# A change to a kernel

A Trainium2 kernel in raw Bass. Each change is traced through the code before it is run; then its result is given, and at the end why.

## The inputs

From the reference program:

~~~python
kernel_name = 'mk_prb_d2_jaxref_r8_9d579f'
~~~

The reference program's inputs, by name, type and shape:

~~~text
L0_attn_x: float32 [16, 512, 128]
L0_attn_ln1_g: float32 [128]
L0_attn_ln1_b: float32 [128]
L0_attn_Wq: float32 [128, 1024]
L0_attn_bq: float32 [1024]
L0_attn_Wk: float32 [128, 1024]
L0_attn_bk: float32 [1024]
L0_attn_Wv: float32 [128, 1024]
L0_attn_bv: float32 [1024]
L0_attn_Wg: float32 [128, 1024]
L0_attn_bg: float32 [1024]
L0_attn_decay_logit: float32 [16]
L0_attn_Wo: float32 [1024, 128]
L0_attn_bo: float32 [128]
L0_attn_ln2_g: float32 [128]
L0_attn_ln2_b: float32 [128]
L0_attn_W1: float32 [128, 512]
L0_attn_b1: float32 [512]
L0_attn_W2: float32 [512, 128]
L0_attn_b2: float32 [128]
L0_ffn_w1_w: float32 [512, 128]
L0_ffn_w1_s: float32 [512]
L0_ffn_w2_w: float32 [512, 128]
L0_ffn_w2_s: float32 [512]
L0_ffn_h1_w: float32 [512, 512]
L0_ffn_h1_s: float32 [512]
L0_ffn_h2_w: float32 [512, 512]
L0_ffn_h2_s: float32 [512]
L0_ffn_w3_w: float32 [128, 512]
L0_ffn_w3_s: float32 [128]
L1_attn_Wq: float32 [128, 128]
L1_attn_Wk: float32 [128, 128]
L1_attn_Wv: float32 [128, 256]
L1_attn_Wg: float32 [128, 256]
L1_attn_gk_w1: float32 [128, 16]
L1_attn_gk_w2: float32 [16, 128]
L1_attn_gk_b2: float32 [128]
L1_attn_g_norm_w: float32 [64]
L1_attn_Wo: float32 [256, 128]
L1_ffn_Wq: float32 [128, 128]
L1_ffn_bq: float32 [128]
L1_ffn_Wk: float32 [128, 128]
L1_ffn_bk: float32 [128]
L1_ffn_Wv: float32 [128, 128]
L1_ffn_bv: float32 [128]
L1_ffn_Wo: float32 [128, 128]
L1_ffn_bo: float32 [128]
L1_ffn_router_w: float32 [128, 1]
L1_ffn_router_b: float32 [1]
L1_ffn_W1: float32 [4, 128, 512]
L1_ffn_b1: float32 [4, 512]
L1_ffn_W2: float32 [4, 512, 128]
L1_ffn_b2: float32 [4, 128]
L1_ffn_ln1_g: float32 [128]
L1_ffn_ln1_b: float32 [128]
L1_ffn_ln2_g: float32 [128]
L1_ffn_ln2_b: float32 [128]
~~~

## The kernel

This version passes the check below. Parts that the changes do not touch are left out, as marked.

~~~python
from contextlib import ExitStack
import concourse.bass as bass
from concourse import mybir
P = 128
BATCH, SEQ = 16, 512
TILES = SEQ // P
EPS = 1e-5
BANK = 512
F32 = mybir.dt.float32
F32R = mybir.dt.float32r
I32 = mybir.dt.int32
ALU = mybir.AluOpType
# ... lines 13 to 16 left out
HID = 512 // P
# ... lines 18 to 30 left out
def prepare_weights(nc, name, raw_dram, split_hi, split_lo, chunks, bias_products=None, psum_bias=None, by_dim=(), base=0):
    widest = max(n for _, n, _ in chunks)
    with ExitStack() as ctx:
        raw = [ctx.enter_context(nc.sbuf_tensor(f"{name}_raw{i}", [P, widest * P], F32)) for i in range(2)]
        loaded = [ctx.enter_context(nc.semaphore(f"{name}_loaded{i}")) for i in range(2)]
        multiplied = ctx.enter_context(nc.semaphore(f"{name}_multiplied"))
        scaled = ctx.enter_context(nc.semaphore(f"{name}_scaled"))
        hi_done = ctx.enter_context(nc.semaphore(f"{name}_hi_done"))
        lo_done = ctx.enter_context(nc.semaphore(f"{name}_lo_done"))
# ... lines 40 to 66 left out
        def _(dve):
            for i, (first, n, _) in enumerate(chunks):
                w = raw[i % 2][:, 0:n * P]
                at = slice((first - base) * P, (first - base + n) * P)
# ... lines 71 to 85 left out
PREP_ROUNDS, PREP_PER_ROUND = 3, 4
# ... lines 87 to 121 left out
    _, kind, i = step
    if kind in ("v", "k", "g", "q", "h1", "w1"):
# ... lines 124 to 127 left out
def layer0_sequences(nc, psum, w_hi, w_lo, w_plain, col, bias, half_bias, decay, rows, ident, s1_half, s12_half, minus_half, eps,
                     d_x, d_x1, d_g1, d_sorted, prep_chunks, table_parts):
    with ExitStack() as ctx:
        def sb(name, shape, dt=F32):
            return ctx.enter_context(nc.sbuf_tensor("a_" + name, shape, dt))
        S = {}
        def sems(*names):
            for n in names:
                S[n] = ctx.enter_context(nc.semaphore("a_" + n))
        def cut(t):
            return slice(t * P, (t + 1) * P)
# ... lines 139 to 149 left out
        x1 = sb("x1", [P, TILES, P])
# ... lines 151 to 187 left out
        def bank(u):
            return psum[:, bank_of[u], :]
        sems("x_in", "xr_in", "x1_out", "g1_out", "pad_set", "pad_out", "prep_in", "prep_hi", "prep_lo", "prep_out", "table_out")
        sems("P_filled", "M_filled", "T_filled", "wo_done")
        sems("gate_t", "h0_hi", "v", "t", "g1", "hT_hi", "ga", "xT_hi", "yT_hi")
        sems("stats", "mv", "xn", "xT_lo", "yT_lo", "gate_w", "h0", "h0_lo", "kv", "scan", "u", "outs", "g1_lo", "x2", "stats2",
             "mv2", "hn", "hT_lo", "x1")
        sems("rs_step", "rs", "xnb", "xb2", "rs2_step", "rs2", "acc")
        FREE = {"xT": ("xT_lo", 1, 1), "yT": ("yT_lo", 1, 1), "hT": ("hT_lo", 1, 1), "w2": ("x1", 1, 1)}
# ... lines 197 to 204 left out
        def live(r):
            return [step for step in order if 0 <= r + L_OF[step[0]] < (PREP_ROUNDS if step[0] == "W" else BATCH)]
        def chunk(n):
            src, dst, by_dim = prep_chunks[n]
# ... lines 209 to 214 left out
            return src, dst, x, hi, lo, width
        x_rows = d_x.rearrange("a (t p) d -> a p t d", p=P)
        x1_rows = d_x1.rearrange("a (t p) d -> a p t d", p=P)
        pad_rows = d_sorted[0:EXPERTS * CAP, :].rearrange("(a n p) w -> a p n w", p=P, a=BATCH)
        block = ctx.enter_context(nc.Block())
        def run(eng, rounds):
            for r in range(-1, 3):
                rounds(0, r, live(r))
            with eng.Fori(3, BATCH - 1) as b:
                rounds(b, 0, order)
            for r in range(BATCH - 1, BATCH + 2):
                rounds(0, r, live(r))
        @block.sync
        def _(sp):
            def rounds(base, add, now):
# ... lines 230 to 234 left out
                for stage, kind, i in now:
                    if stage == "W":
                        if not isinstance(base, int):
# ... lines 238 to 252 stand in the diff
                        sp.wait_ge(S["xn"], upto(stage, 1, 0))
                        sp.dma_start(xin[:, :, :], seq(x_rows, stage)).then_inc(S["x_in"], 16)
                    elif kind == "xr_ld":
                        sp.wait_ge(S["acc"], upto(stage, 1, 0))
                        sp.dma_start(xr[:, :, :], seq(x_rows, stage)).then_inc(S["xr_in"], 16)
                    elif kind == "g1_st":
                        sp.wait_ge(S["g1_lo"], upto(stage, HID, HID))
                        for part, src in enumerate((g1_hi, g1_lo)):
                            sp.dma_start(seq(d_g1[part], stage), src[:, :, :].bitcast(F32)).then_inc(S["g1_out"], 16)
                    elif kind == "x1":
                        sp.wait_ge(S["x1"], upto(stage, 1, 1))
                        sp.dma_start(seq(x1_rows, stage), x1[:, :, :]).then_inc(S["x1_out"], 16)
# ... lines 265 to 268 left out
            sp.wait_ge(S["x1_out"], 16 * BATCH)
            sp.wait_ge(S["g1_out"], 32 * BATCH)
            sp.wait_ge(S["pad_out"], 16 * (BATCH + 1))
            sp.wait_ge(S["prep_out"], 16 * len(prep_chunks))
            sp.wait_ge(S["table_out"], 16 * len(table_parts))
        @block.tensor
        def _(pe):
            def rounds(base, add, now):
                looped = not isinstance(base, int)
                def upto(stage, per, k, back=0):
                    return counted(base, per, (add - back + L_OF[stage]) * per + k)
                def take(u):
                    here = [x for step in now for x in layer0_uses(step)]
                    here = here[:here.index(u)]
                    for back in range(3):
                        if back:
                            if not looped and add - back < -1:
                                return
                            here = [x for step in (order if looped else live(add - back)) for x in layer0_uses(step)]
# ... lines 288 to 292 left out
                def product(out, w_blocks, x_hi, x_lo):
                    last = 3 * len(w_blocks) - 1
                    n = 0
                    for k, w in enumerate(w_blocks):
# ... lines 297 to 300 left out
                def turned(u, src):
                    for t in range(TILES):
                        mm = nc.tensor.transpose(bank(u)[:, cut(t)], src[:, t, :], ident[:, :])
# ... lines 304 to 423 left out
        def _(dve):
            nc.vector.memset(pad[:, :, :], 0.0).then_inc(S["pad_set"], 1)
            dve.wait_ge(S["pad_set"], 1)
            nc.vector.memset(pad[:, :, 2 * P:PAY], float(BATCH * SEQ)).then_inc(S["pad_set"], 1)
            def rounds(base, add, now):
# ... lines 429 to 433 left out
                def low(src, hi, dst, s):
                    nc.vector.tensor_tensor(dst, src, hi.bitcast(F32), ALU.subtract).then_inc(s, 1)
                for stage, kind, i in now:
# ... lines 437 to 523 left out
                    elif kind == "x1":
# ... lines 525 to 527 left out
                        nc.vector.tensor_tensor(x1[:, :, :], bank("w2").rearrange("p (t d) -> p t d", t=TILES), acc[:, :, :],
                                                ALU.add).then_inc(S["x1"], 1)
            run(dve, rounds)
        @block.gpsimd
        def _(pool):
            def rounds(base, add, now):
# ... lines 534 to 537 left out
                for stage, kind, i in now:
# ... lines 539 to 565 left out
                    elif kind == "hn":
                        pool.wait_ge(S["x1"], upto(stage, 1, 0))
# ... lines 568 to 573 left out
def layer0_program(nc, d_x, d_split, d_plain, d_cols, d_rows, d_ident, d_x1, d_g1, d_sorted, prep_chunks, table_parts):
    with ExitStack() as ctx:
        def sb(name, shape, dt=F32):
            return ctx.enter_context(nc.sbuf_tensor("a_" + name, shape, dt))
        def sem(name):
            return ctx.enter_context(nc.semaphore("a_" + name))
# ... lines 580 to 597 left out
        with ExitStack() as c1:
            consts_in = c1.enter_context(nc.semaphore("a_consts_in"))
            consts_done = c1.enter_context(nc.semaphore("a_consts_done"))
            tanh_done = c1.enter_context(nc.semaphore("a_tanh_done"))
            block = c1.enter_context(nc.Block())
            @block.sync
            def _(sp):
                sp.dma_start(cols[:, :], d_cols).then_inc(consts_in, 16)
# ... lines 606 to 630 left out
        with ExitStack() as c2:
            bias_done = c2.enter_context(nc.semaphore("a_bias_done"))
# ... lines 633 to 639 left out
        layer0_sequences(nc, psum, w_hi, w_lo, w_plain, col, bias, half_bias, decay, rows, ident, s1_half, s12_half, minus_half, eps,
                         d_x, d_x1, d_g1, d_sorted, prep_chunks, table_parts)
GH, GDK, GDV = 4, 32, 64
# ... lines 643 to 649 left out
B_GZ = B_W1
# ... lines 651 to 657 left out
B_AT = {n: sum(B_COLN[:i]) for i, n in enumerate(B_COLS)}
B_NCOL = sum(B_COLN)
R_BO, R_RW, R_G1, R_B1, R_G2, R_B2 = range(6)
SPLIT_ROWS = 3 * DH1
QK_ROWS = SPLIT_ROWS + 1
# ... lines 663 to 668 stand in the diff
    at = {p: [] for p in range(PAIRS)}
    def put(p, stage, kind, i=0):
        at[p].append((stage, kind, i))
    put(0, "C2", "xnb_ld")
    put(0, "B2", "mT", 1)
    put(0, "A1", "gz")
    put(1, "C2", "pv", STEPS - 1)
    put(1, "A1", "gzexp")
    put(2, "C2", "ao", HPG - 1)
    put(2, "A1", "gzln")
# ... lines 679 to 681 left out
    put(3, "A1", "vg", 0)
    put(3, "A1r", "r1_st")
    put(4, "C2", "aoT", HPG - 1)
    put(4, "A1", "gz2")
    put(4, "B2", "m_st", 1)
    put(5, "A1", "vg", 2)
    put(5, "A1", "x1r_ld")
    put(6, "C2", "aT")
    put(7, "A1", "eexp")
    put(8, "C2", "mwo")
    put(9, "A1", "gqk")
    put(10, "C2", "norm1")
    put(11, "A1", "mv")
    put(12, "A1", "kT")
    put(12, "A0", "front")
    put(13, "A1", "U")
    put(13, "C2", "xr")
    put(20, "C2", "keys", 0)
# ... lines 700 to 707 stand in the diff
    put(15, "A1", "A", 2)
    put(16, "A0", "xT")
    put(17, "A0", "xTlo")
# ... lines 711 to 714 left out
    put(18, "F", "x1p_ld")
# ... lines 716 to 718 left out
    put(20, "A1", "vcopy", 0)
    put(21, "A0", "Bld", 0)
    put(21, "F", "gelu")
    put(21, "A1", "tanh")
    put(21, "A1", "O", 0)
    put(21, "A1", "O", 1)
# ... lines 725 to 738 stand in the diff
    put(31, "A1", "r1b")
# ... lines 740 to 745 stand in the diff
    for p in range(PAIRS):
        order += [("C", "score", p), ("B", "max", p)]
        if p >= 3 and p % 2 and p != 23:
# ... lines 749 to 755 left out
        order += at[p]
    return order
ATTN_USES = {"xT": ["xT"], "gz": ["gz"], "gqk": ["gq", "gk"], "mqk": ["mq", "mk"], "kT": ["kT"], "U": ["U"],
             "gwo": ["gwo"], "mv": ["mv"], "aT": ["aT"], "mwo": ["mwo"], "rank": ["rank"]}
def ffn_uses(step):
    _, kind, i = step
    if kind == "h2" and i % 2 == 0:
        return [f"h2{i // 2}"]
    return ["w3"] if kind == "w3" and i == 0 else []
def all_uses(step):
    return attention_uses(step) + ffn_uses(step)
def attention_uses(step):
    _, kind, i = step
    if kind in ("vg", "A"):
        return [f"{kind}{i}", f"{kind}{i + 1}"]
    if kind in ("O", "oT", "mT", "aoT"):
        return [f"{kind}{i}"]
# ... lines 773 to 779 stand in the diff
        S = {}
        def sems(*names):
            for n in names:
                S[n] = ctx.enter_context(nc.semaphore("c_" + n))
        def w_block(w, i, n=1):
            return w[:, i * P:(i + n) * P]
        def cut(t):
            return slice(t * P, (t + 1) * P)
        x1 = sb("x1", [P, TILES, P])
        g1_hi = sb("g1_hi", [P, HID, SEQ], F32R)
        g1_lo = sb("g1_lo", [P, HID, SEQ], F32R)
        h2g = sb("h2g", [P, HID, SEQ])
# ... lines 792 to 817 left out
        gate = sb("gate", [P, TILES, GH * GDV])
# ... lines 819 to 853 left out
        slot = sb("slot", [P, TILES])
# ... lines 855 to 860 left out
        def bank(u):
            return psum[:, bank_of[u], :]
# ... lines 863 to 868 left out
        sems("x1", "stats0", "mv0", "xn", "xT_lo", "qk_lo", "z_min", "logsig", "cum", "mid", "qkg", "gate", "u_tmp", "states", "a_ready", "number", "keys", "mask", "ahead", "spot", "slot", "place",
             "o_ms", "o_n", "r1", "row_max", "den", "attn", "x2", "stats1", "mv1", "xh")
        sems("rs_step0", "rs0", "rs_step1", "rs1", "xnb", "h_scale", "h_blk", "vcopy", "o_rms", "o_g", "xg", "xf", "xr", "r1b")
        FREE = {"xT": ("xT_lo", 1, 1), "gq": ("qkg", 2, 1), "gk": ("qkg", 2, 2), "gz": ("z_min", 1, 1),
                "mq": ("qk_lo", 2, 1), "mk": ("qk_lo", 2, 2), "kT": ("kgT", 1, 1), "U": ("states", TILES - 1, TILES - 1),
                "O0": ("o_ready", 2, 1), "O1": ("o_ready", 2, 2), "oT0": ("o_f", 2, 1), "oT1": ("o_f", 2, 2),
                "gwo": ("r1", 1, 1), "mv": ("v_next", 1, 1), "mT0": ("m_neg", 2, 1), "mT1": ("m_neg", 2, 2),
                "aT": ("attn_f", 1, 1), "mwo": ("x2", 1, 1), "rank": ("place", 1, 1)}
        FREE |= {f"vg{t}": ("gate_raw", TILES, t + 1) for t in range(TILES)}
        FREE |= {f"A{h}": ("a_ready", GH, h + 1) for h in range(GH)}
# ... lines 879 to 885 stand in the diff
        xnb_rows = d_xnb.rearrange("a (t p) d -> a p t d", p=P)
        r1_rows = d_r1.rearrange("a (t p) d -> a p t d", p=P)
        block = ctx.enter_context(nc.Block())
        def run(eng, rounds):
            for r in range(-4, 2):
                rounds(0, r, live(r))
            with eng.Fori(2, BATCH - 4) as b:
                rounds(b, 0, order)
            for r in range(BATCH - 4, BATCH + 1):
# ... lines 895 to 900 stand in the diff
                at = B_AT["bq"]
                for g in range(ROWG):
                    for j in range(HPG):
                        sp.dma_start(qk_bias[32 * g + j:32 * g + 32:HPG, :],
                                     d_cols[32 * g + DH1 * j:32 * g + DH1 * j + DH1, at:at + 2]).then_inc(b_loaded, 16)
            def rows_of_ones():
                sp.wait_ge(S["ones_set"], 1)
                for j in range(HPG):
                    for t in range(TILES):
# ... lines 910 to 915 stand in the diff
                def upto(stage, per, k):
                    return counted(base, per, (add + OUT_OF[stage]) * per + k)
                def seq(d, stage):
# ... lines 919 to 925 left out
                for stage, kind, i in now:
                    if kind == "g1_ld":
                        last = uses["F"].index(f"h2{HID - 1}") + 1
                        sp.wait_ge(S["F_filled"], upto(stage, len(uses["F"]), last - len(uses["F"])))
                        for part, dst in enumerate((g1_hi, g1_lo)):
                            sp.dma_start(dst[:, :, :].bitcast(F32), seq(d_g1[part], stage)).then_inc(S["g1_in"], 16)
                    elif kind == "x1p_ld":
                        sp.wait_ge(S["x1_out"], upto(stage, 16, 0))
                        sp.dma_start(x1[:, :, :], seq(x1_rows, stage)).then_inc(S["x1p_in"], 16)
                    elif kind == "x1":
                        sp.wait_ge(S["x1"], upto(stage, 1, 1))
                        sp.dma_start(seq(full_rows, stage), x1[:, :, :]).then_inc(S["x1_out"], 16)
# ... lines 938 to 954 left out
                    elif kind == "qk_st":
                        sp.wait_ge(S["qk_lo"], upto(stage, 2, 2))
                        for w, parts in enumerate(((qk_hi, qk_hi, qk_lo), (qk_hi, qk_lo, qk_hi))):
                            if w:
                                sp.wait_ge(S["max_filled"], upto(stage, PAIRS, -STEPS))
                            for g in reversed(range(ROWG)):
                                for c, src in enumerate(parts):
                                    sp.dma_start(stacked(stage, w, 32 * g + DH1 * c, DH1).rearrange("d j s -> (d j) s"),
                                                 src[32 * g:32 * g + 32, w, :].bitcast(F32)).then_inc(S["qk_st"], 16)
                    elif kind == "Bld":
# ... lines 965 to 968 left out
                        for w, dst in enumerate((bq, bk)):
                            for g in reversed(range(ROWG)):
                                src = stacked(stage, w, 32 * g, SPLIT_ROWS)[:, 2 * i:2 * i + 2, :]
                                sp.dma_start(dst[32 * g:32 * g + SPLIT_ROWS, 2 * i:2 * i + 2, :].bitcast(F32),
                                             src).then_inc(S[f"b_in{i}"], 16)
                    elif kind == "Cld":
                        sp.wait_ge(S["score_filled"], upto(stage, PAIRS, (i - 1) * STEPS))
                        for w, dst in enumerate((cq, ck)):
                            for g in reversed(range(ROWG)):
                                src = stacked(stage, w, 32 * g, SPLIT_ROWS)[:, 2 * i:2 * i + 2, :]
                                sp.dma_start(dst[32 * g:32 * g + SPLIT_ROWS, 2 * i:2 * i + 2, :].bitcast(F32),
# ... lines 980 to 986 left out
            sp.wait_ge(S["r1_out"], 16 * BATCH)
        @block.tensor
        def _(pe):
            def rounds(base, add, now):
                looped = not isinstance(base, int)
                def upto(stage, per, k, back=0):
                    return counted(base, per, (add - back + OUT_OF[stage]) * per + k)
                def take(u, known=""):
                    here = [x for step in now for x in all_uses(step)]
                    here = here[:here.index(u)]
                    for back in range(3):
                        if back:
                            if not looped and add - back < -4:
                                return
                            here = [x for step in (order if looped else live(add - back)) for x in all_uses(step)]
# ... lines 1002 to 1007 left out
                def product(out, w, x_hi, x_lo):
                    hi, lo = w_block(w_hi, w), w_block(w_lo, w)
# ... lines 1010 to 1012 left out
                def turned(out, w, width, t):
                    hi, lo = w_block(w_hi, w, width // P), w_block(w_lo, w, width // P)
                    nc.tensor.matmul(out, xT_hi[:, cut(t)], hi, start=True, stop=False)
                    nc.tensor.matmul(out, xT_hi[:, cut(t)], lo, start=False, stop=False)
                    return nc.tensor.matmul(out, xT_lo[:, cut(t)], hi, start=False, stop=True)
                for stage, kind, i in now:
                    filled = S.get(stage + "_filled")
                    if kind == "warm" and not looped:
                        if add > 0:
                            pe.wait_ge(S["x1"], BATCH)
                        for n in range(WARM):
# ... lines 1024 to 1029 stand in the diff
                            take(f"h2{c}")
                        for k in (i % 2 * 2, i % 2 * 2 + 1):
                            hi, lo = w_block(f_hi, HID * c + k), w_block(f_lo, HID * c + k)
                            nc.tensor.matmul(bank(f"h2{c}"), hi, g1_hi[:, k, :], start=(k == 0), stop=False)
                            nc.tensor.matmul(bank(f"h2{c}"), lo, g1_hi[:, k, :], start=False, stop=False)
                            mm = nc.tensor.matmul(bank(f"h2{c}"), hi, g1_lo[:, k, :], start=False, stop=(k == HID - 1))
                        if i % 2:
                            mm.then_inc(filled, 1)
                    elif kind == "w3":
# ... lines 1039 to 1049 stand in the diff
                        take("xT")
                        for t in range(TILES):
                            mm = nc.tensor.transpose(bank("xT")[:, cut(t)], xn[:, t, :], ident[:, :])
                        mm.then_inc(filled, 1)
                    elif kind in ("gz", "gqk", "mqk"):
                        if kind == "mqk":
                            if not looped:
                                pe.wait_ge(b_loaded, 16 * (2 + ROWG * HPG))
# ... lines 1058 to 1067 left out
                    elif kind == "mv":
                        take("mv")
                        for t in range(TILES):
                            mm = turned(bank("mv")[:, cut(t)], B_MV, P, t)
                        mm.then_inc(filled, 1)
                    elif kind == "kT":
                        pe.wait_ge(S["qkg"], upto(stage, 2, 2))
                        take("kT", "qkg")
                        for t in range(TILES):
                            mm = nc.tensor.transpose(bank("kT")[:, cut(t)], kg[:, cut(t)], ident[:, :])
# ... lines 1078 to 1088 left out
                    elif kind == "A":
                        for h in (i, i + 1):
                            take(f"A{h}")
                        for t in range(TILES):
                            for h in (i, i + 1):
                                g = slice(32 * h, 32 * h + 32)
                                mm = nc.tensor.matmul(bank(f"A{h}")[:, cut(t)], kg[g, cut(t)], qg[g, cut(t)],
# ... lines 1096 to 1098 left out
                    elif kind == "O":
# ... lines 1100 to 1104 left out
                        for t in (2 * i, 2 * i + 1):
                            at = (t % 2) * GH * GDV
                            if t:
                                nc.tensor.matmul(out[:, at:at + GH * GDV], qg[:, cut(t)], h_blk[:, t - 1, :],
                                                 start=True, stop=False, skip_group_check=True)
                            for h in range(GH):
                                mm = nc.tensor.matmul(out[:, at + h * GDV:at + (h + 1) * GDV], a_sb[:, h, cut(t)],
# ... lines 1112 to 1121 left out
                    elif kind == "gwo":
                        pe.wait_ge(S["o_f"], upto(stage, 2, 2))
                        take("gwo", "o_f")
                        for t in range(TILES):
                            for k in range(2):
                                mm = nc.tensor.matmul(bank("gwo")[:, cut(t)], o_f[:, k, cut(t)], w_block(w_plain, B_GWO + k),
                                                      start=(k == 0), stop=(k == 1))
                        mm.then_inc(filled, 1)
                    elif kind == "rank":
                        pe.wait_ge(S["ahead"], upto(stage, 3, 3))
                        take("rank")
                        out = bank("rank")
# ... lines 1134 to 1137 left out
                    elif kind == "max":
# ... lines 1139 to 1142 left out
                        for x in range(2):
                            r = slice(32 * (2 * g2 + x), 32 * (2 * g2 + x) + SPLIT_ROWS)
                            mm = nc.tensor.matmul(psum[:, MAX + x, :], bq[r, j, cut(t)], bk[r, j, :], start=True, stop=True)
                        mm.then_inc(S["max_filled"], 1)
                    elif kind == "mT":
                        pe.wait_ge(S["row_max"], upto(stage, PAIRS, STEPS * (i + 1)))
                        take(f"mT{i}")
                        for t in range(TILES):
                            mm = nc.tensor.transpose(bank(f"mT{i}")[0:8, cut(t)], row_max[:, t, 8 * i:8 * i + 8], ident[:, :])
                        mm.then_inc(filled, 1)
                    elif kind == "score":
# ... lines 1154 to 1160 left out
                        for x in range(2):
                            r = slice(32 * (2 * g2 + x), 32 * (2 * g2 + x) + QK_ROWS)
                            mm = nc.tensor.matmul(psum[:, SCORE + x, :], ck[r, j, cut(kb)], cq[r, j, :], start=True, stop=True)
# ... lines 1164 to 1176 left out
                    elif kind == "aoT":
                        pe.wait_ge(S["ao_ready"], upto(stage, HPG, i + 1))
                        take(f"aoT{i}")
                        for t in range(TILES):
                            mm = nc.tensor.transpose(bank(f"aoT{i}")[:, cut(t)], ao_sb[:, i % 2, cut(t)], ident[:, :])
                        mm.then_inc(filled, 1)
                    elif kind == "aT":
                        pe.wait_ge(S["attn"], upto(stage, HPG, HPG))
                        take("aT")
                        for t in range(TILES):
                            mm = nc.tensor.transpose(bank("aT")[:, cut(t)], attn[:, t, :], ident[:, :])
                        mm.then_inc(filled, 1)
                    elif kind == "mwo":
                        pe.wait_ge(S["attn_f"], upto(stage, 1, 1))
                        take("mwo")
                        for t in range(TILES):
# ... lines 1193 to 1199 stand in the diff
            def rounds(base, add, now):
                def upto(stage, per, k):
                    return counted(base, per, (add + OUT_OF[stage]) * per + k)
# ... lines 1203 to 1205 left out
                for stage, kind, i in now:
                    if kind == "h2" and i % 2:
                        c = i // 2
                        turn_on(f"h2{c}")
                        nc.scalar.copy(h2g[:, c, :], bank(f"h2{c}")).then_inc(S["g2_raw"], 1)
                    elif kind == "gelu":
                        act.wait_ge(S["g2_raw"], upto(stage, HID, HID))
                        for c in range(HID):
                            nc.scalar.activation(h2g[:, c, :], h2g[:, c, :], ACT.Gelu, scale=f_scale[:, c:c + 1]).then_inc(S["g2"], 1)
                    elif kind == "tanh":
# ... lines 1216 to 1218 left out
                        nc.scalar.activation(e_both[:, :, :, :].rearrange("p w t d -> p (w t d)"),
                                             gate[:, :, :].rearrange("p t d -> p (t d)"), ACT.Tanh, scale=0.5).then_inc(S["gate_t"], 1)
                        act.preload_act_table_set("natural_log_exp_and_others")
                    elif kind == "xT":
                        act.wait_ge(S["A1_filled"], upto(stage, len(uses["A1"]), uses["A1"].index("mv") + 1 - len(uses["A1"])))
# ... lines 1224 to 1235 left out
                    elif kind == "vg":
                        for t in (i, i + 1):
# ... lines 1238 to 1240 left out
                            nc.scalar.copy(gate[:, t, :], bank(f"vg{t}")[:, GH * GDV:]).then_inc(S["gate_raw"], 1)
                    elif kind == "eexp":
                        act.wait_ge(S["mid"], upto(stage, 1, 1))
                        act.wait_ge(S["h_blk"], upto(stage, 1, 0))
                        act.wait_ge(S["gate"], upto(stage, 1, 0))
# ... lines 1246 to 1249 left out
                    elif kind == "mqk":
                        if isinstance(base, int):
                            act.wait_ge(b_loaded, 16 * (2 + ROWG * HPG))
                        act.wait_ge(S["qk_st"], upto(stage, 384, 0))
                        for w, u in enumerate(("mq", "mk")):
# ... lines 1255 to 1260 left out
                    elif kind == "osquare":
                        act.wait_ge(S["o_ready"], upto(stage, 2, i + 1))
                        act.wait_ge(S["A1_filled"], upto(stage, len(uses["A1"]), uses["A1"].index("oT1") + 1 - len(uses["A1"])))
# ... lines 1264 to 1293 left out
        def _(dve):
# ... lines 1295 to 1306 left out
            def rounds(base, add, now):
# ... lines 1308 to 1327 left out
                for stage, kind, i in now:
                    if kind == "x1":
                        turn_on("w3")
                        dve.wait_ge(S["x1p_in"], upto(stage, 16, 16))
                        nc.vector.tensor_tensor(x1[:, :, :], bank("w3").rearrange("p (t d) -> p t d", t=TILES), x1[:, :, :],
                                                ALU.add).then_inc(S["x1"], 1)
                    elif kind == "front":
                        dve.wait_ge(S["x1"], upto(stage, 1, 1))
                        norm_stats(stage, 0, x1)
                    elif kind == "front2":
                        dve.wait_ge(S["xnb"], upto(stage, 1, 0))
                        norm_scale(stage, 0, x1, xn).then_inc(S["xn"], 1)
# ... lines 1340 to 1359 left out
                    elif kind == "gate":
                        dve.wait_ge(S["gate_t"], upto(stage, 1, 1))
                        g = gate[:, :, :].rearrange("p t d -> p (t d)")
                        nc.vector.scalar_tensor_tensor(out=g, in0=e_both[:, :, :, :].rearrange("p w t d -> p (w t d)"), scalar=1.0,
                                                       in1=g, op0=ALU.add, op1=ALU.mult).then_inc(S["gate"], 1)
# ... lines 1365 to 1372 left out
                    elif kind == "mqklo":
                        if isinstance(base, int):
                            dve.wait_ge(b_loaded, 16 * (2 + ROWG * HPG))
# ... lines 1376 to 1420 left out
                    elif kind == "max":
                        j, t, g2 = i // 8, i // 2 % TILES, 1 - i % 2
                        dve.wait_ge(S["max_filled"], upto(stage, PAIRS, i + 1))
                        at = 8 * (j // 2) + 4 * g2 + j % 2
# ... lines 1425 to 1445 left out
                    elif kind == "keys":
# ... lines 1447 to 1455 left out
                        at = 2 + 5 * (i - 1)
                        dve.wait_ge(S["keys"], upto(stage, 12, 2 + 4 * (i - 1)))
                        if i == 2:
                            nc.vector.tensor_scalar(keys[:, 5, :], keys[:, 4, :], 0.25, None, ALU.mult).then_inc(S["keys"], 1)
                            dve.wait_ge(S["keys"], upto(stage, 12, at))
                        nc.vector.tensor_copy(keys_i[:, i - 1, :], keys[:, src, :]).then_inc(S["keys"], 1)
                        dve.wait_ge(S["keys"], upto(stage, 12, at + 1))
                        nc.vector.tensor_copy(keys[:, f, :], keys_i[:, i - 1, :]).then_inc(S["keys"], 1)
                        dve.wait_ge(S["keys"], upto(stage, 12, at + 2))
                        nc.vector.tensor_tensor(keys[:, up, :], keys[:, f, :], keys[:, src, :], ALU.is_gt).then_inc(S["keys"], 1)
                        dve.wait_ge(S["keys"], upto(stage, 12, at + 3))
# ... lines 1467 to 1483 left out
                    elif kind == "slot":
# ... lines 1485 to 1492 left out
                        nc.vector.tensor_reduce(slot[:, :], spot[:, :, :].rearrange("p e t -> p t e"), AX.X, ALU.add).then_inc(S["slot"], 1)
                        dve.wait_ge(S["slot"], upto(stage, 2, 1))
                        nc.vector.tensor_copy(slot_i[:, :], slot[:, :]).then_inc(S["slot"], 1)
            run(dve, rounds)
        @block.gpsimd
        def _(pool):
            pool.wait_ge(S["set"], 11)
            def rounds(base, add, now):
# ... lines 1501 to 1510 left out
                for stage, kind, i in now:
# ... lines 1512 to 1539 left out
                    elif kind == "O3":
                        pool.wait_ge(S["o_n"], upto(stage, 1, 1))
                        pool.wait_ge(S["gate"], upto(stage, 1, 1))
                        nc.gpsimd.tensor_tensor(o_n[:, :, :], o_n[:, :, :], gate[:, :, :], ALU.mult).then_inc(S["o_g"], 1)
# ... lines 1544 to 1556 left out
                    elif kind == "scatter":
                        pool.wait_ge(S["r1_back"], upto(stage, 16, 16))
                        pool.wait_ge(S["number"], upto(stage, 1, 1))
                        pool.wait_ge(S["slot"], upto(stage, 2, 2))
# ... lines 1561 to 1565 left out
            pool.wait_ge(S["sorted"], 16 * TILES * BATCH)
# ... lines 1567 to 1571 left out
def experts(nc, psum, ident, rows, minus_half, eps, place, place0, d_sorted, d_table, d_out):
    with ExitStack() as ctx:
        def sb(name, shape, dt=F32):
            return ctx.enter_context(nc.sbuf_tensor("d_" + name, shape, dt))
        S = {}
        def sems(*names):
            for n in names:
                S[n] = ctx.enter_context(nc.semaphore("d_" + n))
        def cut(t):
            return slice(t * P, (t + 1) * P)
# ... lines 1582 to 1781 left out
        def _(pool):
# ... lines 1783 to 1789 left out
            for k in range(GROUPS):
# ... lines 1791 to 1794 left out
                for t in range(TILES):
                    nc.gpsimd.indirect_dma_start(out_rows, bass.IndirectOffsetOnAxis(ap=token[:, k % OB, t:t + 1], axis=0),
                                                 out_sb[:, k % OB, t, :], None, bounds_check=BATCH * SEQ - 1,
# ... lines 1798 to 1809 left out
def prepared(d_split, d_f, d_b, d_table):
    chunks = [(HANDED["split"][:, (A_H2 + HID * c) * P:(A_H2 + HID * c + HID) * P], d_f[:, :, HID * c * P:(HID * c + HID) * P], False)
              for c in range(HID)]
    for first, n in ((0, 4), (4, 2), (B_MQ, 2), (B_MV, 1)):
        chunks.append((d_split[:, first * P:(first + n) * P], d_b[:, :, first * P:(first + n) * P], first == B_MQ))
# ... lines 1815 to 1819 left out
def plain_parts(d_plain, d_cols, d_b2, d_table):
    parts = []
    for e in range(EXPERTS):
        parts.append((d_table[e, :, T_W2:T_W2 + HID * P], d_plain[:, (D_W2 + HID * e) * P:(D_W2 + HID * e + HID) * P]))
        parts.append((d_table[e, :, T_B1:T_B1 + HID], d_cols[:, B_AT["b1"] + HID * e:B_AT["b1"] + HID * e + HID]))
        parts.append((d_table[e, :, T_B2:T_B2 + P], d_b2[e:e + 1, :].to_broadcast([P, P])))
    return parts
def layer1(nc, d_x1, d_split, d_plain, d_cols, d_rows, d_ident, d_causal, d_gk, d_b2, d_qk, d_mrow, d_out):
    d_stack = nc.dram_tensor("stack_scratch", (BATCH, 2, P, HPG, SEQ), F32, kind="Internal").ap()
    d_g1 = nc.dram_tensor("g1_scratch", (2, BATCH, P, HID, SEQ), F32, kind="Internal").ap()
    d_f = nc.dram_tensor("f_split_scratch", (P, 2, HID * HID * P), F32, kind="Internal").ap()
    d_b = nc.dram_tensor("b_split_scratch", (P, 2, B_GZ * P), F32, kind="Internal").ap()
    d_full = nc.dram_tensor("x1_full_scratch", (BATCH, SEQ, P), F32, kind="Internal").ap()
    d_xnb = nc.dram_tensor("xnb_scratch", (BATCH, SEQ, P), F32, kind="Internal").ap()
    d_r1 = nc.dram_tensor("r1_scratch", (BATCH, SEQ, P), F32, kind="Internal").ap()
    d_sorted = nc.dram_tensor("sorted_scratch", (EXPERTS * CAP + SEQ, PAY), F32, kind="Internal").ap()
    d_table = nc.dram_tensor("expert_scratch", (EXPERTS, P, T_ROW), F32, kind="Internal").ap()
    layer0_program(nc, *(HANDED[n] for n in ("x", "split", "plain", "cols", "rows", "ident", "x1")), d_g1, d_sorted,
                   prepared(d_split, d_f, d_b, d_table), plain_parts(d_plain, d_cols, d_b2, d_table))
    clear_released(nc)
    with ExitStack() as ctx:
        def sb(name, shape, dt=F32):
            return ctx.enter_context(nc.sbuf_tensor("b_" + name, shape, dt))
# ... lines 1843 to 1851 left out
        place0 = sb("place0", [P, EXPERTS])
        place = sb("place", [P, EXPERTS])
        token0 = sb("token0", [P, TILES])
        bo_row = sb("bo_row", [P, P])
        minus_half = sb("minus_half", [P, HEADS1])
        eps = sb("eps", [P, TILES])
        psum = ctx.enter_context(nc.psum_tensor("b_psum", [P, 8, BANK], F32))
        f_loaded = ctx.enter_context(nc.semaphore("b_f_loaded"))
        b_loaded = ctx.enter_context(nc.semaphore("b_b_loaded"))
        c2 = ctx.enter_context(ExitStack())
        f_hi = c2.enter_context(nc.sbuf_tensor("b_f_hi", [P, HID * HID * P], F32R))
        f_lo = c2.enter_context(nc.sbuf_tensor("b_f_lo", [P, HID * HID * P], F32R))
        f_w3 = c2.enter_context(nc.sbuf_tensor("b_f_w3", [P, HID * P], F32))
        f_scale = c2.enter_context(nc.sbuf_tensor("b_f_scale", [P, HID], F32))
        def col(name, i=0):
            return cols[:, B_AT[name] + i:B_AT[name] + i + 1]
        def w_block(w, i, n=1):
            return w[:, i * P:(i + n) * P]
        with ExitStack() as c1:
# ... lines 1871 to 1875 left out
            w3_in = c1.enter_context(nc.semaphore("b_w3_in"))
            ins_done = c1.enter_context(nc.semaphore("b_consts_in"))
            set_done = c1.enter_context(nc.semaphore("b_set_done"))
            wide_done = c1.enter_context(nc.semaphore("b_wide_done"))
            mm_done = c1.enter_context(nc.semaphore("b_mm_done"))
            fold_done = c1.enter_context(nc.semaphore("b_fold_done"))
            block = c1.enter_context(nc.Block())
            @block.sync
            def _(sp):
                for dst, src in ((cols[:, :], d_cols), (rows[:, :, :], d_rows), (ident[:, :], d_ident),
                                 (causal[:, :], d_causal), (gk[:, :, :], d_gk),
                                 (w_plain[:, :], d_plain[:, D_MWO * P:])):
                    sp.dma_start(dst, src).then_inc(ins_done, 16)
# ... lines 1889 to 1896 stand in the diff
            def _(dve):
                nc.vector.memset(minus_half[:, :], -0.5).then_inc(set_done, 1)
                nc.vector.memset(eps[:, :], EPS).then_inc(set_done, 1)
                nc.vector.memset(one[:, :], 1.0).then_inc(wide_done, 1)
# ... lines 1901 to 1908 left out
                for k in range(GH * GDV // P):
                    w = w_block(w_plain, B_GWO + k)
                    nc.vector.tensor_scalar(w, w, col("g_norm", k), 0.5, ALU.mult, ALU.mult).then_inc(set_done, 1)
                dve.wait_ge(w3_in, 48)
                for k in range(HID):
                    nc.vector.tensor_tensor(w_block(f_w3, k), w_block(f_w3, k), w3_row[:, :], ALU.mult).then_inc(set_done, 1)
# ... lines 1915 to 1920 left out
                nc.vector.tensor_copy(w_block(w_hi, B_GZ), gz[:, :]).then_inc(fold_done, 1)
                dve.wait_ge(fold_done, 2)
                nc.vector.tensor_tensor(w_block(w_lo, B_GZ), gz[:, :], w_block(w_hi, B_GZ).bitcast(F32),
                                        ALU.subtract).then_inc(fold_done, 1)
            @block.tensor
            def _(pe):
                pe.wait_ge(wide_done, 2)
                nc.tensor.matmul(psum[:, 2, 0:1], causal[:, :], one[:, :], start=True, stop=True).then_inc(mm_done, 1)
                nc.tensor.matmul(psum[:, 0, 0:P], bv_wide[:, :], w_block(w_plain, B_MWO), start=True, stop=True).then_inc(mm_done, 1)
# ... lines 1930 to 1936 stand in the diff
    import numpy as np
    import concourse.bacc as _bacc
    from concourse.bass_utils import run_bass_kernel_spmd as _run
# ... lines 1940 to 1977 left out
    x1 = nc.dram_tensor("x1_scratch", (BATCH, SEQ, P), F32, kind="Internal").ap()
    qk = nc.dram_tensor("qk_scratch", (2, 2, P, SEQ), F32, kind="Internal").ap()
    mrow = nc.dram_tensor("max_scratch", (2, HEADS1, SEQ), F32, kind="Internal").ap()
    out = nc.dram_tensor("out_0", (BATCH, SEQ, P), F32, kind="ExternalOutput").ap()
    layer0(nc, d["in_x"], d["in_a_split"], d["in_a_plain"], d["in_a_cols"], d["in_a_rows"], d["in_ident"], x1)
    layer1(nc, x1, d["in_b_split"], d["in_b_plain"], d["in_b_cols"], d["in_b_rows"], d["in_ident"], d["in_causal"],
# ... lines 1984 to 1986 left out
~~~

## The check

Each version is built for the chip and then run in the instruction-level simulator with its race detector on. The run must end, and the outputs must be finite and agree with the reference within bounds. A version can fail by a data race, a semaphore race, a deadlock, NaN or inf, wrong values, a read of memory that it has not written, or a refusal by the build. The simulator fills memory that was never written with NaN and refuses most reads of bytes that still belong to an earlier tile. The race detector takes semaphore waits and drains, with what follows from them, as order. Queue order serves between TensorE's matmuls and transposes, except in the row-tile case below; on another engine it does not order a compute instruction's write after an earlier compute instruction's read, whatever the distance. It also counts as data races, when nothing orders them, two engines on one PSUM bank and 32-partition quadrant, reads included; two matmuls from different row tiles of one tiling mode into one bank and quadrant; and two Pool instructions in which different Q7 cores both read or both write the same 16 partitions, the cores being counted from each operand's start partition. A wait on an engine's compute instruction covers its earlier compute instructions. Most reads of SBUF or PSUM bytes last written under another tensor's name are refused, padding included.

## Change 1, to the kernel above

~~~diff
--- before.py
+++ after.py
@@ -238,15 +238,16 @@
                             continue
                         n = PREP_PER_ROUND * add + i
                         src, dst, _, _, _, width = chunk(n)
-                        if n == PREP_PER_ROUND and kind == "prep_ld":
-                            for d, plain in table_parts:
-                                sp.dma_start(d, plain).then_inc(S["table_out"], 16)
                         if kind == "prep_ld":
                             sp.wait_ge(S["prep_lo"], n)
                             sp.dma_start(prep_raw[:, 0:width], src).then_inc(S["prep_in"], 16)
                         elif kind == "prep_st":
                             sp.wait_ge(S["prep_lo"], n + 1)
                             sp.dma_start(dst, prep[:, :, 0:width].bitcast(F32)).then_inc(S["prep_out"], 16)
+                            if n >= len(prep_chunks) - len(table_parts) // 2:
+                                at = 2 * (n - len(prep_chunks) + len(table_parts) // 2)
+                                for d, plain in table_parts[at:at + 2]:
+                                    sp.dma_start(d, plain).then_inc(S["table_out"], 16)
                     elif kind == "pad":
                         sp.dma_start(seq(pad_rows, stage), pad[:, :, :].to_broadcast([P, CAP // SEQ, PAY])).then_inc(S["pad_out"], 16)
                     elif kind == "x_ld":
@@ -663,6 +664,7 @@
 WARM, WARM_AT = 5, range(0, 32, 2)
 OUT_OF = {"F0": 4, "F": 3, "A0": 2, "A1": 1, "B": 1, "B2": 0, "C": 0, "A1r": 0, "C2": -1}
 H2_AT = (2, 6, 7, 10, 13, 15, 17, 19)
+W3_AT = (23, 25, 27, 30)
 STEPS = TILES * HPG
 PAIRS = 2 * STEPS
 def attention_order():
@@ -700,8 +702,8 @@
     put(21, "C2", "keys", 1)
     put(21, "C2", "keys", 2)
     put(21, "C2", "ahead")
-    put(25, "C2", "rank")
-    put(26, "C2", "slot")
+    put(30, "C2", "rank")
+    put(31, "C2", "slot")
     put(9, "C2", "r1_ld")
     put(14, "A1", "A", 0)
     put(14, "A0", "front2")
@@ -725,14 +727,11 @@
     put(22, "F0", "g1_ld")
     put(21, "A1", "ocopy", 0)
     put(21, "A1", "ocopy", 1)
-    put(24, "A1", "osquare", 0)
-    put(24, "A1", "osquare", 1)
-    put(24, "A1", "gate")
+    put(23, "A1", "osquare", 0)
+    put(23, "A1", "osquare", 1)
+    put(23, "A1", "gate")
     put(24, "A1", "O2")
-    put(24, "F", "w3", 0)
     put(25, "A1", "O3")
-    put(26, "F", "w3", 1)
-    put(27, "F", "x1")
     put(28, "A1", "oT", 0)
     put(29, "A1", "oT", 1)
     put(31, "A1", "gwo")
@@ -740,6 +739,9 @@
     put(31, "C2", "scatter")
     for n, p in enumerate(H2_AT):
         put(p, "F", "h2", n)
+    for t, p in enumerate(W3_AT):
+        put(p, "F", "w3", t)
+    put(31, "F", "x1")
     for p in WARM_AT:
         put(p, "idle", "warm")
     order = []
@@ -773,7 +775,7 @@
     return ATTN_USES.get(kind, [])
 def attention(nc, psum, w_hi, w_lo, w_plain, col, qk_bias, ident, causal, bo_row, rows, minus_half, eps,
               f_hi, f_lo, f_w3, f_scale, expert_id, place, token0, d_x1, d_g1, d_full, d_stack, d_xnb, d_r1, d_sorted,
-              f_loaded, b_loaded, d_b, d_cols):
+              f_loaded, b_loaded, d_f, d_b, d_cols):
     with ExitStack() as ctx:
         def sb(name, shape, dt=F32):
             return ctx.enter_context(nc.sbuf_tensor("c_" + name, shape, dt))
@@ -879,7 +881,7 @@
         FREE |= {f"h2{c}": ("g2_raw", HID, c + 1) for c in range(HID)} | {"w3": ("x1", 1, 1)}
         FREE |= {f"aoT{j}": ("attn", HPG, j + 1) for j in range(HPG)}
         def live(r):
-            few = r in (-2, -1) or BATCH - 3 <= r < BATCH
+            few = r == -1 or BATCH - 3 <= r < BATCH
             return [step for step in order if (few if step[0] == "idle" else 0 <= r + OUT_OF[step[0]] < BATCH)]
         x1_rows = d_x1.rearrange("a (t p) d -> a p t d", p=P)
         full_rows = d_full.rearrange("a (t p) d -> a p t d", p=P)
@@ -895,6 +897,11 @@
                 rounds(0, r, live(r))
         @block.sync
         def _(sp):
+            def dense_weights():
+                for c in range(HID):
+                    at = slice(HID * c * P, (HID * c + HID) * P)
+                    for part, dst in enumerate((f_hi, f_lo)):
+                        sp.dma_start(dst[:, at].bitcast(F32), d_f[:, part, at]).then_inc(f_loaded, 16)
             def rest_of_weights():
                 for part, dst in enumerate((w_hi, w_lo)):
                     sp.dma_start(dst[:, 0:B_GZ * P].bitcast(F32), d_b[:, part, :]).then_inc(b_loaded, 16)
@@ -910,6 +917,7 @@
                         sp.dma_start(ck[SPLIT_ROWS:P:32, j, cut(t)].bitcast(F32), ones_row[0:ROWG, :]).then_inc(S["ones_in"], 16)
             def rounds(base, add, now):
                 if isinstance(base, int) and add == -3:
+                    dense_weights()
                     rest_of_weights()
                 if isinstance(base, int) and add == -2:
                     rows_of_ones()
@@ -1024,6 +1032,8 @@
                             nc.tensor.matmul(psum[:, FFN[0] if add > 0 else PV, :], w_block(f_hi, n), f_hi[:, 0:BANK], start=True, stop=True)
                     elif kind == "h2":
                         c = i // 2
+                        if not looped and add == -3:
+                            pe.wait_ge(f_loaded, 32 * (c + 1))
                         if i == 0:
                             pe.wait_ge(S["g1_in"], upto(stage, 32, 32))
                         if i % 2 == 0:
@@ -1039,11 +1049,10 @@
                         if i == 0:
                             pe.wait_ge(S["g2"], upto(stage, HID, HID))
                             take("w3")
-                        for t in (2 * i, 2 * i + 1):
-                            for k in range(HID):
-                                mm = nc.tensor.matmul(bank("w3")[:, cut(t)], h2g[:, k, cut(t)], w_block(f_w3, k),
-                                                      start=(k == 0), stop=(k == HID - 1))
-                        if i:
+                        for k in range(HID):
+                            mm = nc.tensor.matmul(bank("w3")[:, cut(i)], h2g[:, k, cut(i)], w_block(f_w3, k),
+                                                  start=(k == 0), stop=(k == HID - 1))
+                        if i == TILES - 1:
                             mm.then_inc(filled, 1)
                     elif kind == "xT":
                         pe.wait_ge(S["xn"], upto(stage, 1, 1))
@@ -1193,7 +1202,6 @@
                             mm = nc.tensor.matmul(bank("mwo")[:, cut(t)], attn_f[:, cut(t)], w_block(w_plain, B_MWO),
                                                   start=True, stop=True)
                         mm.then_inc(filled, 1)
-            pe.wait_ge(f_loaded, 32)
             run(pe, rounds)
         @block.scalar
         def _(act):
@@ -1889,8 +1897,6 @@
                 for dst, src in ((f_w3[:, :], HANDED["plain"][:, A_W3 * P:]), (w3_row[:, :], HANDED["rows"][:, 2, :]),
                                  (f_scale[:, :], HANDED["cols"][:, A_AT["h2s"]:A_AT["h2s"] + HID])):
                     sp.dma_start(dst, src).then_inc(w3_in, 16)
-                for part, dst in enumerate((f_hi, f_lo)):
-                    sp.dma_start(dst[:, :].bitcast(F32), d_f[:, part, :]).then_inc(f_loaded, 16)
                 sp.wait_ge(ins_done, 6 * 16)
                 sp.wait_ge(w3_in, 48)
             @block.vector
@@ -1930,7 +1936,7 @@
                 nc.tensor.matmul(psum[:, 1, 0:P], gk[:, 0, :], gk[:, 1, :], start=True, stop=True).then_inc(mm_done, 1)
         attention(nc, psum, w_hi, w_lo, w_plain, col, qk_bias, ident, causal, bo_row, rows, minus_half, eps,
                   f_hi, f_lo, f_w3, f_scale, expert_id, place, token0, d_x1, d_g1, d_full, d_stack, d_xnb, d_r1, d_sorted,
-                  f_loaded, b_loaded, d_b, d_cols)
+                  f_loaded, b_loaded, d_f, d_b, d_cols)
         c2.close()
         experts(nc, psum, ident, rows, minus_half, eps, place, place0, d_sorted, d_table, d_out)
 def kernel(**inputs):
~~~

### Trace

1. The diff, hunk by hunk.
 - Layer 0 `sync`: the `table_parts` copies move from one burst at `n == PREP_PER_ROUND` to two after each late `prep_st`; semaphore `table_out`.
 - `W3_AT` added. `rank` moves 25→30, `slot` 26→31; `osquare` and `gate` 24→23; `w3` becomes four steps at 23, 25, 27, 30; `x1` moves 27→31.
 - `attention` gains the argument `d_f`.
 - `live`: the warm steps lose round -2.
 - `dense_weights` loads `f_hi` and `f_lo` in eight DMAs on `f_loaded`, at round -3.
 - PE `h2`: `wait_ge(f_loaded, 32 * (c + 1))` in round -3.
 - PE `w3`: one 128-column cut per step.
 - `pe.wait_ge(f_loaded, 32)` before `run`, and the two old loads, are removed.

2. Table copies. Does every part still get copied? `plain_parts` appends three parts per expert, so the length is 3·EXPERTS. With EXPERTS even, half the list is the number of trips, and each trip takes `table_parts[at:at + 2]` from `at = 0`; the last trip has `at = len - 2`. With 12 chunks and 12 parts, for example, n = 6..11 gives at = 0, 2, .., 10. EXPERTS and the tail of `prepared` are in left-out lines. The final `sp.wait_ge(S["table_out"], 16 * len(table_parts))` asks for the full total, so the order of arrival among these copies does not matter to it. No failure shows here.

3. The w3 split. `h2g[:, k, cut(i)]` by `w_block(f_w3, k)` writes `bank("w3")[:, cut(i)]`. For i = 0: columns 0–127, k = 0..3 with `start=(k == 0)`. For i = 3: columns 384–511, and `mm.then_inc(filled, 1)` fires there only. Each accumulation group is complete before the next group's `start` clears the bank's bits, so finished cuts keep their data. PE program order puts the last matmul last, and `turn_on("w3")` still sees one increment per stage. `ffn_uses` lists `w3` for i == 0 only, which matches the single `take("w3")`.

4. Position of `w3`. The last `h2` is at pair 19, `gelu` at 21, `w3` 0 at 23 behind `pe.wait_ge(S["g2"], upto(stage, HID, HID))`. Parts 1–3 come after it on PE, so the wait covers them. `h2g` is refilled from the next round's `h2` on, whose bank reuse goes through `take`. Could the next `h2` copies overwrite `h2g` before `w3` 3 has read it? The next copy comes from `h2` at pair 6 of the next round, after `w3` 3 in PE order, and its `turn_on` waits for the PE's increment. That is closed by PE order plus the fill wait.

5. `x1` at 31. The `put(31, "F", "x1")` comes after the `w3` puts, and `w3` 3 sits at 30. DVE waits for `w3`, adds, increments `x1`; `sync` at the same step waits for `x1` and stores. `front` at pair 12 of the next round waits `S["x1"]`, so it still follows. PE needs nothing from pair 31's `x1` until the next `take` of that bank, so no cycle appears.

6. `rank` at 30, `slot` at 31, `scatter` at 31. In `at[31]` the `slot` put comes earlier than `scatter`, and the pool waits `slot` at 2 per stage. `ahead` at 21 precedes `rank`. `take("rank")` derives its predecessor from the order itself. `gate` at 23 waits for `gate_t` (tanh at 21); `O3` at 25 waits for `gate`. `osquare` waits for `o_ready`. These waits move with the steps.

7. Warm matmuls read `f_hi[:, 0:BANK]`. Could they run before the load? `few = r == -1 or ...` leaves the first of them in round -1. F has `OUT_OF` 3, so `h2` first runs in round -3, and its last wait there is for 32·4 = 128. That is all eight DMAs, before any round -1 step on PE. Closed.

8. The source `d_f`. Layer 0 ends its `sync` program on `prep_out` at `16 * len(prep_chunks)`, so the split weights are in DRAM before `attention` begins.

9. `f_loaded` by hand. `dense_weights` issues, with no wait between them, c = 0 hi, c = 0 lo, c = 1 hi, .., c = 3 lo: eight DMAs, each `.then_inc(f_loaded, 16)`, total 128. PE in round -3: c = 0 waits 32, c = 1 waits 64, c = 2 waits 96, c = 3 waits 128. Is value 32 proof that the two DMAs for c = 0 have landed?

10. All eight may be in flight when PE waits. The Trainium skill's page on DMA states that completion is not FIFO per issuing engine. It also says that DMAs sharing a semaphore in flight can fill each other's count, since each SDMA engine adds its own +1. So 32 may be made of the c = 1 loads, or of parts of several, while columns 0–511 of `f_hi` or `f_lo` are still being written. The same holds at 64 and 96; only 128 is unambiguous.

11. Does another line order the loads? `dense_weights` contains no `sp.wait_ge`. The `g1_in` wait at i == 0 covers the g1 loads, not these DMAs. The old code issued two DMAs and waited for 32, the full total, so it had no partial count. Other partial loads use one semaphore per slice, `S[f"b_in{i}"]`. Nothing closes the suspicion for c = 0, 1, 2.

12. Weighing. The schedule moves hold by their own waits. The partial waits on `f_loaded` can be met by different increments on every build of this version, and the first is PE's wait for 32 in round -3. The consequence on data is an unordered read of `f_hi` against its load, but the wait itself is met first. The forecast is a semaphore race, with a data race on the `f_hi`/`f_lo` columns as the second reading of the same fault.

Verdict before the run: it fails with a semaphore race (chance of passing: 10 in 100).

### Result

The version failed with a semaphore race.

~~~text
SemaphoreRace: PE (I-4934) waits for semaphore $160 b_f_loaded >= 32, which can be met by SP (I-4012) (incremented it to 16), SP (I-4013) (incremented it to 32) and also by SP (I-4018) (incremented it to 112), SP (I-4019) (incremented it to 128): on hardware the wait may pass after either.
~~~

## Trying a fix

Steps 9 to 11 found it: PE I-4934 wants 32 from I-4012 and I-4013 (c = 0), yet I-4018 and I-4019 (c = 3, counts 112 and 128) are unordered. Each pair must be issued after the previous pair has landed; waiting on SP needs no further semaphores.

~~~diff
--- before.py
+++ after.py
@@ -900,4 +900,6 @@
             def dense_weights():
                 for c in range(HID):
+                    if c:
+                        sp.wait_ge(f_loaded, 32 * c)
                     at = slice(HID * c * P, (HID * c + HID) * P)
                     for part, dst in enumerate((f_hi, f_lo)):
~~~

Before pair c is issued, SP has seen 32 * c, the exact total of all earlier pairs. Later increments therefore follow those that PE's wait counts, at 32, 64 and 96; 128 is the full total. SP waits only for its own DMAs, so no cycle arises. The main remaining risk is a hidden fault in the moved `rank`, `slot` and `x1` steps, whose bank assignment is left out. Chance of passing: 84 in 100.

The patched version passed the check.

The run confirms that SP's wait before each later pair settles PE's partial counts; the patched version was not run on a chip. It adds more order than needed: the four pairs no longer overlap, and later SP work, `rest_of_weights` included, starts after 96. "Each pair must be issued after the previous pair has landed" is too strong: a semaphore per slice would also serve. Per-slice waits remain.

## Why change 1 failed

A wait on a shared semaphore proves its loads only if no increment outside its count can arrive first. That follows from the message and the Trainium skill's DMA page. Before the change, two loads met one wait for their full total, 32. On a chip PE could also read columns of `f_hi` or `f_lo` that have not landed; that page reports such stale reads on trn2. No run on a chip is shown.

The trace in hindsight. The forecast was right, and by the reported cause. Steps 9 and 10 decided it; step 11 checked that no other line orders the loads.

Step 4 agrees with the printed lines: `H2_AT` is (2, 6, 7, ...), and `h2` 0 at pair 2 issues no copy because of `i % 2`, so the first copy comes at pair 6. The body of `turn_on` is left out, so the fill wait in that step rests on an unseen line. Step 5 overlooks one PE wait: in the first closing warm round, BATCH - 3, the warm step does `pe.wait_ge(S["x1"], BATCH)` with no `take`. It comes after the last `x1` at pair 31 of the round before, so it adds no cycle and the step's conclusion stands. Steps 2 and 6 also rest on left-out lines. The pass of the patched version shows no fault in the moved steps or table copies, though no run tested those hunks alone.

To carry over. When several DMAs share one semaphore, check for each wait that no increment outside its count can help to meet it. A wait for the full total of all of them is safe. A partial count is safe when the later DMAs are issued only after the counted ones have landed, or only after that wait has passed; otherwise give each slice its own semaphore.
